# A change to a kernel

A Trainium2 kernel in raw Bass. Each change is traced through the code before it is run; then its result is given, and at the end why.

## The inputs

From the reference program:

~~~python
kernel_name = 'mk_conv_seq_d2_conv_nchw16_375fdd'
_drawn_inputs = setup_inputs
def setup_inputs(seed: int = 0):
    np.random.seed(seed)
    _w = jnp.asarray
    def _rec_inputs():
        import jax
        import jax.numpy as jnp
        _gk = jax.random.key(seed)
        x = -0.000125 + 0.9999 * jax.random.normal(jax.random.fold_in(_gk, 1), (32, 16, 256, 256), jnp.float32)
        return x
    x = _rec_inputs()
    def _L0_conv_setup():
        import jax, jax.numpy as jnp
        import numpy as np
        C = 16
        HID = 128
        B, H, W = (32, 256, 256)
        key = jax.random.key(seed)
        ks = jax.random.split(key, 6)
        x = jax.random.normal(ks[0], (B, C, H, W), dtype=jnp.float32)
        conv_w = jax.random.normal(ks[1], (C, C, 3, 3), dtype=jnp.float32) * (1.0 / np.sqrt(C * 9))
        w1 = jax.random.normal(ks[2], (HID, C), dtype=jnp.float32) * (1.0 / np.sqrt(C))
        b1 = jax.random.normal(ks[3], (HID,), dtype=jnp.float32) * 0.01
        w2 = jax.random.normal(ks[4], (C, HID), dtype=jnp.float32) * (1.0 / np.sqrt(HID))
        b2 = jax.random.normal(ks[5], (C,), dtype=jnp.float32) * 0.01
        return {'x': x, 'conv_w': conv_w, 'w1': w1, 'b1': b1, 'w2': w2, 'b2': b2}
    _L0_conv_all = _L0_conv_setup()
    _L0_conv_in = {k: v for k, v in _L0_conv_all.items() if k in ('conv_w', 'w1', 'b1', 'w2', 'b2', )}
    del _L0_conv_all
    def _L1_conv_setup():
        import jax, jax.numpy as jnp
        import numpy as np
        def _conv2d_same(x, w, b):
            y = jax.lax.conv_general_dilated(x, w, window_strides=(1, 1), padding=((1, 1), (1, 1)), dimension_numbers=('NCHW', 'OIHW', 'NCHW'))
            return y + b[None, :, None, None]
        key = jax.random.key(seed)
        ks = jax.random.split(key, 5)
        B, C, H, W = (16, 16, 512, 512)
        K = 3
        bound = float(np.sqrt(1.0 / (C * K * K)))
        x = jax.random.normal(ks[0], (B, C, H, W), dtype=jnp.float32)
        w1 = jax.random.uniform(ks[1], (C, C, K, K), minval=-bound, maxval=bound, dtype=jnp.float32)
        b1 = jax.random.uniform(ks[2], (C,), minval=-bound, maxval=bound, dtype=jnp.float32)
        w2 = jax.random.uniform(ks[3], (C, C, K, K), minval=-bound, maxval=bound, dtype=jnp.float32)
        b2 = jax.random.uniform(ks[4], (C,), minval=-bound, maxval=bound, dtype=jnp.float32)
        return {'x': x, 'w1': w1, 'b1': b1, 'w2': w2, 'b2': b2}
    _L1_conv_all = _L1_conv_setup()
    _L1_conv_in = {k: v for k, v in _L1_conv_all.items() if k in ('w1', 'b1', 'w2', 'b2', )}
    del _L1_conv_all
    return {
        "x": x,
        "L0_conv_conv_w": _L0_conv_in["conv_w"],
        "L0_conv_w1": _L0_conv_in["w1"],
        "L0_conv_b1": _L0_conv_in["b1"],
        "L0_conv_w2": _L0_conv_in["w2"],
        "L0_conv_b2": _L0_conv_in["b2"],
        "L1_conv_w1": _L1_conv_in["w1"],
        "L1_conv_b1": _L1_conv_in["b1"],
        "L1_conv_w2": _L1_conv_in["w2"],
        "L1_conv_b2": _L1_conv_in["b2"],
    }
def setup_inputs(seed=0):
    import zlib
    import numpy as np
    out = dict(_drawn_inputs(seed))
    spreads = {}
    factors = {'L0_conv_b1': 8.0, 'L0_conv_b2': 7.696, 'L1_conv_b1': 4.333}
    for name, (base, spread) in spreads.items():
        noise = np.random.default_rng([zlib.crc32(name.encode()), seed]).standard_normal(out[name].shape)
        drawn = base * np.exp(spread * noise) if base else spread * noise
        out[name] = jnp.asarray(drawn.astype(out[name].dtype))
    for name, factor in factors.items():
        out[name] = (out[name] * factor).astype(out[name].dtype)
    return out
~~~

## The kernel

This version passes the check below.

~~~python
import numpy as np
import concourse.bass as bass
import concourse.mybir as mybir
from contextlib import ExitStack
IMAGES, CH, H, W = 32, 16, 256, 256
HID = 128
SIDE = 2
PAIRS = IMAGES // SIDE
ROWS = 6
PITCH = H + 2
STEPS = PAIRS * PITCH // ROWS
WP = W + 2
QUAD = 32
P = 128
TAPS = 3
NEW = ROWS * CH
STACKED = 4
assert PITCH % ROWS == 0 and STEPS % 2 == 0
def build_program(nc, xt, conv0_w, conv1_w, conv2_w, mix1_w, mix2_w, mix1_b, x1_b, c1_b, out_b,
                  x1_mask, c1_mask, out):
    f32, f32r = mybir.dt.float32, mybir.dt.float32r
    ALU, ACT = mybir.AluOpType, mybir.ActivationFunctionType
    with ExitStack() as ctx:
        def sbuf(name, shape, dt=f32):
            return ctx.enter_context(nc.sbuf_tensor(name, shape, dt))
        def sem(name):
            return ctx.enter_context(nc.semaphore(name))
        conv0 = sbuf("conv0", [P, TAPS, NEW])
        conv1 = sbuf("conv1", [P, TAPS, NEW])
        conv2 = sbuf("conv2", [P, TAPS, P])
        mix1_raw = sbuf("mix1_raw", [P, ROWS, HID])
        mix1_hi = sbuf("mix1_hi", [P, ROWS, HID], f32r)
        mix1_lo = sbuf("mix1_lo", [P, ROWS, HID], f32r)
        mix2 = sbuf("mix2", [P, 2, QUAD])
        mix1_bias = sbuf("mix1_bias", [P, 1])
        x1_bias = sbuf("x1_bias", [P, 1])
        c1_bias = sbuf("c1_bias", [P, 1])
        out_bias = sbuf("out_bias", [P, 1])
        x1_keep = sbuf("x1_keep", [P, STEPS])
        c1_keep = sbuf("c1_keep", [P, STEPS])
        x1_bias_at = sbuf("x1_bias_at", [P, STEPS])
        c1_bias_at = sbuf("c1_bias_at", [P, STEPS])
        x_in = [sbuf(f"x_in{i}", [P, SIDE, WP]) for i in range(2)]
        x_b = [sbuf(f"x_b{i}", [NEW, SIDE, W]) for i in range(2)]
        stack_a = sbuf("stack_a", [P, SIDE * W], f32r)
        stack_b = sbuf("stack_b", [P, SIDE * W], f32r)
        hid = sbuf("hid", [P, ROWS, SIDE * W])
        x1 = [sbuf(f"x1_{i}", [P, SIDE, WP]) for i in range(2)]
        c1 = [sbuf(f"c1_{i}", [P, SIDE, WP]) for i in range(2)]
        out_sb = [sbuf(f"out_sb{i}", [P, SIDE, W]) for i in range(2)]
        y_ps = ctx.enter_context(nc.psum_tensor("y_ps", [P, SIDE * W], f32))
        h_ps = [ctx.enter_context(nc.psum_tensor(f"h_ps{i}", [P, 2, SIDE * W], f32)) for i in range(2)]
        upd_ps = ctx.enter_context(nc.psum_tensor("upd_ps", [P, SIDE * W], f32))
        c1_ps = ctx.enter_context(nc.psum_tensor("c1_ps", [P, SIDE * W], f32))
        c2_ps = ctx.enter_context(nc.psum_tensor("c2_ps", [P, SIDE * W], f32))
        weights_loaded = sem("weights_loaded")
        x_loaded = [sem(f"x_loaded{i}") for i in range(2)]
        stored = [sem(f"stored{i}") for i in range(2)]
        cleared = sem("cleared")
        mix1_split = sem("mix1_split")
        tables_ready = sem("tables_ready")
        y_done = sem("y_done")
        y_hi = sem("y_hi")
        y_lo = sem("y_lo")
        h_done = sem("h_done")
        relu_act = sem("relu_act")
        relu_dve = sem("relu_dve")
        upd_done = sem("upd_done")
        xb_ready = sem("xb_ready")
        x1_ready = sem("x1_ready")
        c1_done = sem("c1_done")
        c1_main = sem("c1_main")
        c1_carry = sem("c1_carry")
        c2_done = sem("c2_done")
        out_ready = sem("out_ready")
        LOADS = 11
        block = ctx.enter_context(nc.Block())
        PEELED = 3
        LOOPS = (STEPS - 1 - PEELED) // 2
        def steps(engine, step, first=0, last=True):
            for t in range(first, PEELED):
                step(t, t % 2, t // 2)
            with engine.Fori(0, LOOPS) as j:
                step(2 * j + PEELED, 1, j + PEELED // 2)
                step(2 * j + PEELED + 1, 0, j + PEELED // 2 + 1)
            if last:
                step(STEPS - 1, 1, (STEPS - 1) // 2)
        def after(t, n):
            return not isinstance(t, int) or t > n
        @block.sync
        def _(sp):
            def load_x(t, b):
                first = t * NEW
                edges = xt[bass.ds(first, 8 * CH), :].rearrange("(r c) w -> r c w", c=CH)[0:8:7]
                sp.dma_start(x_in[b][NEW:P].rearrange("p s w -> p (s w)"),
                             edges).then_inc(x_loaded[b], 16)
                sp.dma_start(x_in[b][0:NEW].rearrange("p s w -> p (s w)"),
                             xt[bass.ds(first + CH, NEW), :]).then_inc(x_loaded[b], 16)
            def store_out(t, b):
                sp.dma_start(out[bass.ds(t * NEW, QUAD), :],
                             out_sb[b][NEW:P].rearrange("p s w -> p (s w)")).then_inc(stored[b], 16)
                sp.dma_start(out[bass.ds(t * NEW + QUAD, NEW - QUAD), :],
                             out_sb[b][0:NEW - QUAD].rearrange("p s w -> p (s w)")).then_inc(stored[b], 16)
            load_x(0, 0)
            for dst, src in ((conv0, conv0_w), (conv1, conv1_w), (conv2, conv2_w), (mix1_raw, mix1_w),
                             (mix2, mix2_w), (mix1_bias, mix1_b), (x1_bias, x1_b), (c1_bias, c1_b),
                             (out_bias, out_b), (x1_keep, x1_mask), (c1_keep, c1_mask)):
                sp.dma_start(dst[:], src).then_inc(weights_loaded, 16)
            load_x(1, 1)
            def step(t, b, half):
                sp.wait_ge(y_done, t)
                sp.wait_ge(xb_ready, t)
                load_x(t + 1, 1 - b)
                sp.wait_ge(out_ready, t)
                store_out(t - 1, 1 - b)
            steps(sp, step, first=1, last=False)
            for t in (STEPS - 1, STEPS):
                sp.wait_ge(out_ready, t)
                store_out(t - 1, (t - 1) % 2)
            for b in range(2):
                sp.wait_ge(stored[b], 32 * (STEPS // 2))
        @block.gpsimd
        def _(pool):
            for tile in (*x1, *c1, stack_a, stack_b):
                view = tile[:] if tile.dtype == f32 else tile[:].bitcast(f32)
                nc.gpsimd.memset(view, 0.0).then_inc(cleared, 1)
        @block.tensor
        def _(pe):
            def conv(ps, weights, src, outs):
                for tap in range(TAPS):
                    last = nc.tensor.matmul(ps[0:outs, :], weights[:, tap, :], src[:, :, tap:tap + W],
                                            start=(tap == 0), stop=(tap == TAPS - 1))
                return last
            def step(t, b, half):
                pe.wait_ge(x_loaded[b], half * 32 + 32)
                if after(t, 0):
                    pe.wait_ge(y_lo, t)
                conv(y_ps, conv0, x_in[b], NEW).then_inc(y_done, 1)
                if after(t, 0):
                    pe.wait_ge(x1_ready, t)
                    if after(t, 1):
                        pe.wait_ge(c1_carry, t - 1)
                    conv(c1_ps, conv1, x1[1 - b], NEW).then_inc(c1_done, 1)
                pe.wait_ge(y_lo, t + 1)
                if not after(t, 0):
                    pe.wait_ge(mix1_split, 2)
                for pair in range(ROWS // 2):
                    if pair == 2:
                        pe.wait_ge(relu_act, 2 * t + 1)
                    elif pair == 1 and after(t, 0):
                        pe.wait_ge(relu_act, 2 * t)
                    elif pair == 0 and after(t, 0):
                        pe.wait_ge(relu_dve, t)
                    for k in range(2):
                        row = 2 * pair + k
                        stack = stack_a if row < STACKED else stack_b
                        dst = h_ps[(pair + b) % 2][:, k, :]
                        nc.tensor.matmul(dst, mix1_hi[:, row, :], stack[:], start=True, stop=False)
                        last = nc.tensor.matmul(dst, mix1_lo[:, row, :], stack[:], start=False, stop=True)
                    last.then_inc(h_done, 1)
                if after(t, 0):
                    pe.wait_ge(c1_main, t)
                    if after(t, 1):
                        pe.wait_ge(out_ready, t - 1)
                    conv(c2_ps, conv2, c1[1 - b], P).then_inc(c2_done, 1)
                pe.wait_ge(relu_act, 2 * t + 2)
                pe.wait_ge(relu_dve, t + 1)
                for k in range(2):
                    for pair in range(ROWS // 2):
                        q = QUAD * pair
                        last = nc.tensor.matmul(upd_ps[q:q + QUAD, :], mix2[:, k, :], hid[:, 2 * pair + k, :],
                                                start=(k == 0), stop=(k == 1))
                last.then_inc(upd_done, 1)
            pe.wait_ge(weights_loaded, 16 * LOADS)
            steps(pe, step)
            pe.wait_ge(x1_ready, STEPS)
            pe.wait_ge(c1_carry, STEPS - 1)
            conv(c1_ps, conv1, x1[1], NEW).then_inc(c1_done, 1)
            pe.wait_ge(c1_main, STEPS)
            pe.wait_ge(out_ready, STEPS - 1)
            conv(c2_ps, conv2, c1[1], P).then_inc(c2_done, 1)
        @block.scalar
        def _(act):
            def c1_of(t, b):
                at = t - 1
                act.wait_ge(c1_done, t)
                if after(t, 1):
                    act.wait_ge(c2_done, t - 1)
                nc.scalar.activation(c1[1 - b][0:NEW, :, 1:1 + W], wide(c1_ps[0:NEW, :]), ACT.Relu,
                                     bias=c1_bias_at[0:NEW, bass.ds(at, 1)],
                                     scale=c1_keep[0:NEW, bass.ds(at, 1)]).then_inc(c1_main, 1)
            def carry_of(t, b):
                at = t - 1
                nc.scalar.activation(c1[b][NEW:P, :, 1:1 + W], wide(c1_ps[NEW - QUAD:NEW, :]), ACT.Relu,
                                     bias=c1_bias_at[NEW - QUAD:NEW, bass.ds(at, 1)],
                                     scale=c1_keep[NEW - QUAD:NEW, bass.ds(at, 1)]).then_inc(c1_carry, 1)
            def relu(t, pair, b):
                act.wait_ge(h_done, 3 * t + pair + 1)
                nc.scalar.activation(hid[:, 2 * pair:2 * pair + 2, :], h_ps[(pair + b) % 2][:], ACT.Relu,
                                     bias=mix1_bias[:, 0:1]).then_inc(relu_act, 1)
            def step(t, b, half):
                act.wait_ge(y_done, t + 1)
                if after(t, 0):
                    act.wait_ge(h_done, 3 * t)
                nc.scalar.copy(stack_a[0:64, :], y_ps[0:64, :]).then_inc(y_hi, 1)
                nc.scalar.copy(stack_b[64:96, :], y_ps[64:96, :]).then_inc(y_hi, 1)
                act.wait_ge(x_loaded[b], half * 32 + 32)
                if after(t, 0):
                    act.wait_ge(x1_ready, t)
                nc.scalar.activation(x_b[b][:], x_in[b][0:NEW, :, 1:1 + W], ACT.Identity,
                                     bias=x1_bias_at[0:NEW, bass.ds(t, 1)]).then_inc(xb_ready, 1)
                if after(t, 0):
                    c1_of(t, b)
                if after(t, 0):
                    act.wait_ge(upd_done, t)
                relu(t, 0, b)
                if after(t, 0):
                    carry_of(t, b)
                relu(t, 2, b)
            act.wait_ge(cleared, 6)
            act.wait_ge(tables_ready, 2)
            steps(act, step)
            c1_of(STEPS, 0)
        @block.vector
        def _(dve):
            def out_of(t, b, half_before):
                dve.wait_ge(c2_done, t)
                if after(t, 2):
                    dve.wait_ge(stored[1 - b], half_before * 32)
                nc.vector.scalar_tensor_tensor(out_sb[1 - b][:], wide(c2_ps[:]), out_bias[:, 0:1],
                                               x1[1 - b][:, :, 1:1 + W], ALU.add, ALU.add
                                               ).then_inc(out_ready, 1)
            def step(t, b, half):
                dve.wait_ge(y_hi, 2 * t + 2)
                nc.vector.tensor_tensor(stack_a[64:128, :], y_ps[0:64, :], stack_a[0:64, :].bitcast(f32),
                                        ALU.subtract)
                nc.vector.tensor_tensor(stack_b[96:128, :], y_ps[64:96, :], stack_b[64:96, :].bitcast(f32),
                                        ALU.subtract).then_inc(y_lo, 1)
                dve.wait_ge(h_done, 3 * t + 2)
                if after(t, 0):
                    dve.wait_ge(upd_done, t)
                nc.vector.tensor_scalar(hid[:, 2:4, :], h_ps[(1 + b) % 2][:], mix1_bias[:, 0:1], 0.0,
                                        ALU.add, ALU.max).then_inc(relu_dve, 1)
                if after(t, 0):
                    out_of(t, b, half if b else half - 1)
                dve.wait_ge(upd_done, t + 1)
                dve.wait_ge(xb_ready, t + 1)
                if after(t, 0):
                    dve.wait_ge(c1_done, t)
                    dve.wait_ge(out_ready, t)
                nc.vector.scalar_tensor_tensor(x1[b][0:NEW, :, 1:1 + W], wide(upd_ps[0:NEW, :]),
                                               x1_keep[0:NEW, bass.ds(t, 1)], x_b[b][:],
                                               ALU.mult, ALU.add)
                nc.vector.scalar_tensor_tensor(x1[1 - b][NEW:P, :, 1:1 + W], wide(upd_ps[NEW - QUAD:NEW, :]),
                                               x1_keep[NEW - QUAD:NEW, bass.ds(t, 1)], x_b[b][NEW - QUAD:NEW],
                                               ALU.mult, ALU.add).then_inc(x1_ready, 1)
            dve.wait_ge(weights_loaded, 16 * LOADS)
            nc.vector.tensor_copy(mix1_hi[:], mix1_raw[:]).then_inc(mix1_split, 1)
            dve.wait_ge(mix1_split, 1)
            nc.vector.tensor_tensor(mix1_lo[:], mix1_raw[:], mix1_hi[:].bitcast(f32),
                                    ALU.subtract).then_inc(mix1_split, 1)
            nc.vector.tensor_scalar(x1_bias_at[:], x1_keep[:], x1_bias[:, 0:1], None, ALU.mult
                                    ).then_inc(tables_ready, 1)
            nc.vector.tensor_scalar(c1_bias_at[:], c1_keep[:], c1_bias[:, 0:1], None, ALU.mult
                                    ).then_inc(tables_ready, 1)
            steps(dve, step)
            out_of(STEPS, 0, STEPS // 2 - 1)
def wide(ap):
    return ap.rearrange("p (s w) -> p s w", s=SIDE)
def banded(w, rows_in, rows_out, places):
    m = np.zeros((P, TAPS, places * CH), w.dtype)
    for i, ri in enumerate(rows_in):
        for o, ro in rows_out.items():
            if 0 <= ri - ro + 1 < 3:
                m[i * CH:(i + 1) * CH, :, o * CH:(o + 1) * CH] = w[:, :, ri - ro + 1, :].transpose(1, 2, 0)
    return m
def kernel(x, L0_conv_conv_w, L0_conv_w1, L0_conv_b1, L0_conv_w2, L0_conv_b2,
           L1_conv_w1, L1_conv_b1, L1_conv_w2, L1_conv_b2):
    import concourse.bacc as bacc
    from concourse.bass_utils import run_bass_kernel_spmd
    f = np.float32
    x, cw, w1, b1, w2, b2, d1, e1, d2, e2 = (np.asarray(a) for a in (
        x, L0_conv_conv_w, L0_conv_w1, L0_conv_b1, L0_conv_w2, L0_conv_b2,
        L1_conv_w1, L1_conv_b1, L1_conv_w2, L1_conv_b2))
    tall = np.zeros((1 + PAIRS * PITCH + 8, CH, SIDE, WP), f)
    body = tall[1:1 + PAIRS * PITCH].reshape(PAIRS, PITCH, CH, SIDE, WP)
    body[:, :H, :, :, 1:1 + W] = x.reshape(PAIRS, SIDE, CH, H, W).transpose(0, 3, 2, 1, 4)
    w1t = w1.T
    mix1 = np.zeros((P, ROWS, HID), f)
    for r in range(ROWS):
        for at in ((r * CH, 64 + r * CH) if r < STACKED else (r * CH, QUAD + r * CH)):
            mix1[at:at + CH, r] = w1t
    mix2 = np.zeros((P, 2, QUAD), f)
    for k in range(2):
        mix2[:, k, k * CH:(k + 1) * CH] = w2.T
    inside = np.arange(STEPS * ROWS).reshape(STEPS, ROWS) % PITCH
    x1_mask = np.zeros((P, STEPS), f)
    x1_mask[:NEW] = np.repeat((inside < H).T, CH, 0)
    inside = (np.arange(STEPS * ROWS).reshape(STEPS, ROWS) - 1) % PITCH
    c1_mask = np.zeros((P, STEPS), f)
    c1_mask[:NEW] = np.repeat((inside < H).T, CH, 0)
    arrays = {
        "xt": tall.reshape(-1, SIDE * WP),
        "conv0_w": banded(cw, (0, 1, 2, 3, 4, 5, -1, 6), {i: i for i in range(ROWS)}, ROWS),
        "conv1_w": banded(d1, (0, 1, 2, 3, 4, 5, -2, -1), {i: i - 1 for i in range(ROWS)}, ROWS),
        "conv2_w": banded(d2, (-1, 0, 1, 2, 3, 4, -3, -2), {0: 0, 1: 1, 2: 2, 3: 3, 6: -2, 7: -1}, 8),
        "mix1_w": mix1, "mix2_w": mix2,
        "mix1_b": b1.reshape(P, 1),
        "x1_b": np.tile(b2, 8).reshape(P, 1), "c1_b": np.tile(e1, 8).reshape(P, 1),
        "out_b": np.tile(e2, 8).reshape(P, 1),
        "x1_mask": x1_mask, "c1_mask": c1_mask,
    }
    nc = bacc.Bacc("TRN2", target_bir_lowering=False, num_devices=1)
    args = {}
    for name, a in arrays.items():
        arrays[name] = a = np.ascontiguousarray(a)
        args[name] = nc.dram_tensor(name, a.shape, mybir.dt.from_np(a.dtype), kind="ExternalInput").ap()
    out = nc.dram_tensor("out", (STEPS * NEW, SIDE * W), mybir.dt.float32, kind="ExternalOutput").ap()
    build_program(nc, out=out, **args)
    r = run_bass_kernel_spmd(nc, [arrays], core_ids=[0])
    got = np.asarray(r.results[0]["out"]).reshape(STEPS * ROWS, CH, SIDE, W)
    got = got.reshape(PAIRS, PITCH, CH, SIDE, W)[:, 2:].transpose(0, 3, 2, 1, 4)
    return np.ascontiguousarray(got).reshape(IMAGES, CH, H, W)
~~~

## The check

Each version is built for the chip and then run in the instruction-level simulator with its race detector on. The run must end, and the outputs must be finite and agree with the reference within bounds. A version can fail by a data race, a semaphore race, a deadlock, NaN or inf, wrong values, a read of memory that it has not written, or a refusal by the build. The simulator fills memory that was never written with NaN and refuses most reads of bytes that still belong to an earlier tile.

## Change 1, to the kernel above

~~~diff
--- before.py
+++ after.py
@@ -5,17 +5,22 @@
 IMAGES, CH, H, W = 32, 16, 256, 256
 HID = 128
 SIDE = 2
+COLS = SIDE * W
 PAIRS = IMAGES // SIDE
 ROWS = 6
 PITCH = H + 2
-STEPS = PAIRS * PITCH // ROWS
+BLOCKS = PAIRS * PITCH // ROWS
 WP = W + 2
 QUAD = 32
 P = 128
 TAPS = 3
 NEW = ROWS * CH
-STACKED = 4
-assert PITCH % ROWS == 0 and STEPS % 2 == 0
+DUOS = ROWS // 2
+Y_AT = (64, 96, 0)
+LAG = 4
+RING = 4
+PEELED = 2 * RING
+assert PITCH % ROWS == 0 and BLOCKS % RING == 0
 def build_program(nc, xt, conv0_w, conv1_w, conv2_w, mix1_w, mix2_w, mix1_b, x1_b, c1_b, out_b,
                   x1_mask, c1_mask, out):
     f32, f32r = mybir.dt.float32, mybir.dt.float32r
@@ -23,40 +28,43 @@
     with ExitStack() as ctx:
         def sbuf(name, shape, dt=f32):
             return ctx.enter_context(nc.sbuf_tensor(name, shape, dt))
+        def psum(name, shape):
+            return ctx.enter_context(nc.psum_tensor(name, shape, f32))
         def sem(name):
             return ctx.enter_context(nc.semaphore(name))
-        conv0 = sbuf("conv0", [P, TAPS, NEW])
-        conv1 = sbuf("conv1", [P, TAPS, NEW])
+        conv0 = sbuf("conv0", [P, TAPS, P])
+        conv1 = sbuf("conv1", [P, TAPS, P])
         conv2 = sbuf("conv2", [P, TAPS, P])
-        mix1_raw = sbuf("mix1_raw", [P, ROWS, HID])
-        mix1_hi = sbuf("mix1_hi", [P, ROWS, HID], f32r)
-        mix1_lo = sbuf("mix1_lo", [P, ROWS, HID], f32r)
+        mix1_raw = sbuf("mix1_raw", [P, 2, HID])
+        mix1_hi = sbuf("mix1_hi", [P, 2, HID], f32r)
+        mix1 = sbuf("mix1", [P, 2, HID], f32r)
         mix2 = sbuf("mix2", [P, 2, QUAD])
         mix1_bias = sbuf("mix1_bias", [P, 1])
         x1_bias = sbuf("x1_bias", [P, 1])
         c1_bias = sbuf("c1_bias", [P, 1])
         out_bias = sbuf("out_bias", [P, 1])
-        x1_keep = sbuf("x1_keep", [P, STEPS])
-        c1_keep = sbuf("c1_keep", [P, STEPS])
-        x1_bias_at = sbuf("x1_bias_at", [P, STEPS])
-        c1_bias_at = sbuf("c1_bias_at", [P, STEPS])
-        x_in = [sbuf(f"x_in{i}", [P, SIDE, WP]) for i in range(2)]
+        x1_keep = sbuf("x1_keep", [P, BLOCKS])
+        c1_keep = sbuf("c1_keep", [P, BLOCKS])
+        x1_bias_at = sbuf("x1_bias_at", [P, BLOCKS])
+        c1_bias_at = sbuf("c1_bias_at", [P, BLOCKS])
+        x_in = [sbuf(f"x_in{i}", [P, SIDE, WP]) for i in range(RING)]
         x_b = [sbuf(f"x_b{i}", [NEW, SIDE, W]) for i in range(2)]
-        stack_a = sbuf("stack_a", [P, SIDE * W], f32r)
-        stack_b = sbuf("stack_b", [P, SIDE * W], f32r)
-        hid = sbuf("hid", [P, ROWS, SIDE * W])
-        x1 = [sbuf(f"x1_{i}", [P, SIDE, WP]) for i in range(2)]
+        y_parts = [sbuf(f"y_parts{i}", [P, DUOS, COLS], f32r) for i in range(2)]
+        hid = sbuf("hid", [P, ROWS, COLS])
+        x1 = [sbuf(f"x1_{i}", [P, SIDE, WP]) for i in range(RING)]
         c1 = [sbuf(f"c1_{i}", [P, SIDE, WP]) for i in range(2)]
         out_sb = [sbuf(f"out_sb{i}", [P, SIDE, W]) for i in range(2)]
-        y_ps = ctx.enter_context(nc.psum_tensor("y_ps", [P, SIDE * W], f32))
-        h_ps = [ctx.enter_context(nc.psum_tensor(f"h_ps{i}", [P, 2, SIDE * W], f32)) for i in range(2)]
-        upd_ps = ctx.enter_context(nc.psum_tensor("upd_ps", [P, SIDE * W], f32))
-        c1_ps = ctx.enter_context(nc.psum_tensor("c1_ps", [P, SIDE * W], f32))
-        c2_ps = ctx.enter_context(nc.psum_tensor("c2_ps", [P, SIDE * W], f32))
+        y_ps = psum("y_ps", [P, COLS])
+        h_ps = [psum(f"h_ps{i}", [P, 2, COLS]) for i in range(2)]
+        upd_ps = psum("upd_ps", [P, COLS])
+        c1_ps = psum("c1_ps", [P, COLS])
+        c2_ps = psum("c2_ps", [P, COLS])
         weights_loaded = sem("weights_loaded")
-        x_loaded = [sem(f"x_loaded{i}") for i in range(2)]
+        x_loaded = [sem(f"x_loaded{i}") for i in range(RING)]
+        y_doubled = [sem(f"y_doubled{i}") for i in range(2)]
         stored = [sem(f"stored{i}") for i in range(2)]
         cleared = sem("cleared")
+        unused_set = sem("unused_set")
         mix1_split = sem("mix1_split")
         tables_ready = sem("tables_ready")
         y_done = sem("y_done")
@@ -69,209 +77,243 @@
         xb_ready = sem("xb_ready")
         x1_ready = sem("x1_ready")
         c1_done = sem("c1_done")
-        c1_main = sem("c1_main")
-        c1_carry = sem("c1_carry")
+        c1_new = sem("c1_new")
+        c1_ready = sem("c1_ready")
         c2_done = sem("c2_done")
         out_ready = sem("out_ready")
         LOADS = 11
         block = ctx.enter_context(nc.Block())
-        PEELED = 3
-        LOOPS = (STEPS - 1 - PEELED) // 2
-        def steps(engine, step, first=0, last=True):
-            for t in range(first, PEELED):
-                step(t, t % 2, t // 2)
-            with engine.Fori(0, LOOPS) as j:
-                step(2 * j + PEELED, 1, j + PEELED // 2)
-                step(2 * j + PEELED + 1, 0, j + PEELED // 2 + 1)
-            if last:
-                step(STEPS - 1, 1, (STEPS - 1) // 2)
-        def after(t, n):
-            return not isinstance(t, int) or t > n
+        def exists(n):
+            return not isinstance(n, int) or 0 <= n < BLOCKS
+        def uses(rnd, k, m):
+            return RING // m * rnd + k // m
+        def steps(engine, step):
+            for k in range(PEELED):
+                step(0, k)
+            with engine.Fori(PEELED // RING, BLOCKS // RING - 1) as rnd:
+                for k in range(RING):
+                    step(rnd, k)
+            for k in range(BLOCKS - RING, BLOCKS + LAG):
+                step(0, k)
         @block.sync
         def _(sp):
-            def load_x(t, b):
-                first = t * NEW
+            def load_x(n, b):
+                first = n * NEW
                 edges = xt[bass.ds(first, 8 * CH), :].rearrange("(r c) w -> r c w", c=CH)[0:8:7]
+                sp.dma_start(x_in[b][0:NEW].rearrange("p s w -> p (s w)"),
+                             xt[bass.ds(first + CH, NEW), :]).then_inc(x_loaded[b], 16)
                 sp.dma_start(x_in[b][NEW:P].rearrange("p s w -> p (s w)"),
                              edges).then_inc(x_loaded[b], 16)
-                sp.dma_start(x_in[b][0:NEW].rearrange("p s w -> p (s w)"),
-                             xt[bass.ds(first + CH, NEW), :]).then_inc(x_loaded[b], 16)
-            def store_out(t, b):
-                sp.dma_start(out[bass.ds(t * NEW, QUAD), :],
-                             out_sb[b][NEW:P].rearrange("p s w -> p (s w)")).then_inc(stored[b], 16)
-                sp.dma_start(out[bass.ds(t * NEW + QUAD, NEW - QUAD), :],
-                             out_sb[b][0:NEW - QUAD].rearrange("p s w -> p (s w)")).then_inc(stored[b], 16)
+            def step(rnd, k):
+                t = RING * rnd + k
+                if exists(t):
+                    sp.wait_ge(y_lo, DUOS * (t + 1))
+                    if exists(t - 2):
+                        sp.wait_ge(h_done, DUOS * (t - 1))
+                    sp.dma_start(y_parts[k % 2][64:P].bitcast(f32),
+                                 y_parts[k % 2][0:64].bitcast(f32)).then_inc(y_doubled[k % 2], 16)
+                if exists(t + 2) and exists(t - 2):
+                    sp.wait_ge(xb_ready, t - 1)
+                    load_x(t + 2, (k + 2) % RING)
+                if exists(t - LAG):
+                    sp.wait_ge(out_ready, t - LAG + 1)
+                    first, b = (t - LAG) * NEW, k % 2
+                    sp.dma_start(out[bass.ds(first, QUAD), :],
+                                 out_sb[b][NEW:P].rearrange("p s w -> p (s w)")).then_inc(stored[b], 16)
+                    sp.dma_start(out[bass.ds(first + QUAD, NEW - QUAD), :],
+                                 out_sb[b][0:NEW - QUAD].rearrange("p s w -> p (s w)")).then_inc(stored[b], 16)
             load_x(0, 0)
-            for dst, src in ((conv0, conv0_w), (conv1, conv1_w), (conv2, conv2_w), (mix1_raw, mix1_w),
+            for dst, src in ((conv0, conv0_w), (mix1_raw, mix1_w), (conv1, conv1_w), (conv2, conv2_w),
                              (mix2, mix2_w), (mix1_bias, mix1_b), (x1_bias, x1_b), (c1_bias, c1_b),
                              (out_bias, out_b), (x1_keep, x1_mask), (c1_keep, c1_mask)):
                 sp.dma_start(dst[:], src).then_inc(weights_loaded, 16)
-            load_x(1, 1)
-            def step(t, b, half):
-                sp.wait_ge(y_done, t)
-                sp.wait_ge(xb_ready, t)
-                load_x(t + 1, 1 - b)
-                sp.wait_ge(out_ready, t)
-                store_out(t - 1, 1 - b)
-            steps(sp, step, first=1, last=False)
-            for t in (STEPS - 1, STEPS):
-                sp.wait_ge(out_ready, t)
-                store_out(t - 1, (t - 1) % 2)
+            for n in range(1, RING):
+                load_x(n, n)
+            steps(sp, step)
             for b in range(2):
-                sp.wait_ge(stored[b], 32 * (STEPS // 2))
+                sp.wait_ge(stored[b], 32 * (BLOCKS // 2))
         @block.gpsimd
         def _(pool):
-            for tile in (*x1, *c1, stack_a, stack_b):
-                view = tile[:] if tile.dtype == f32 else tile[:].bitcast(f32)
-                nc.gpsimd.memset(view, 0.0).then_inc(cleared, 1)
+            for tile in (*x1, *c1):
+                nc.gpsimd.memset(tile[:], 0.0).then_inc(cleared, 1)
         @block.tensor
         def _(pe):
-            def conv(ps, weights, src, outs):
-                for tap in range(TAPS):
-                    last = nc.tensor.matmul(ps[0:outs, :], weights[:, tap, :], src[:, :, tap:tap + W],
+            def step(rnd, k):
+                t = RING * rnd + k
+                n_y, n_h, n_upd, n_c1, n_c2 = t, t - 1, t - 2, t - 3, t - 4
+                def product(ps, q, weights, src, tap):
+                    rows = slice(QUAD * q, QUAD * (q + 1))
+                    return nc.tensor.matmul(ps[rows, :], weights[:, tap, rows], src[:, :, tap:tap + W],
                                             start=(tap == 0), stop=(tap == TAPS - 1))
-                return last
-            def step(t, b, half):
-                pe.wait_ge(x_loaded[b], half * 32 + 32)
-                if after(t, 0):
-                    pe.wait_ge(y_lo, t)
-                conv(y_ps, conv0, x_in[b], NEW).then_inc(y_done, 1)
-                if after(t, 0):
-                    pe.wait_ge(x1_ready, t)
-                    if after(t, 1):
-                        pe.wait_ge(c1_carry, t - 1)
-                    conv(c1_ps, conv1, x1[1 - b], NEW).then_inc(c1_done, 1)
-                pe.wait_ge(y_lo, t + 1)
-                if not after(t, 0):
-                    pe.wait_ge(mix1_split, 2)
-                for pair in range(ROWS // 2):
-                    if pair == 2:
-                        pe.wait_ge(relu_act, 2 * t + 1)
-                    elif pair == 1 and after(t, 0):
-                        pe.wait_ge(relu_act, 2 * t)
-                    elif pair == 0 and after(t, 0):
-                        pe.wait_ge(relu_dve, t)
-                    for k in range(2):
-                        row = 2 * pair + k
-                        stack = stack_a if row < STACKED else stack_b
-                        dst = h_ps[(pair + b) % 2][:, k, :]
-                        nc.tensor.matmul(dst, mix1_hi[:, row, :], stack[:], start=True, stop=False)
-                        last = nc.tensor.matmul(dst, mix1_lo[:, row, :], stack[:], start=False, stop=True)
-                    last.then_inc(h_done, 1)
-                if after(t, 0):
-                    pe.wait_ge(c1_main, t)
-                    if after(t, 1):
-                        pe.wait_ge(out_ready, t - 1)
-                    conv(c2_ps, conv2, c1[1 - b], P).then_inc(c2_done, 1)
-                pe.wait_ge(relu_act, 2 * t + 2)
-                pe.wait_ge(relu_dve, t + 1)
-                for k in range(2):
-                    for pair in range(ROWS // 2):
-                        q = QUAD * pair
-                        last = nc.tensor.matmul(upd_ps[q:q + QUAD, :], mix2[:, k, :], hid[:, 2 * pair + k, :],
-                                                start=(k == 0), stop=(k == 1))
-                last.then_inc(upd_done, 1)
+                def y(q, tap):
+                    if exists(n_y):
+                        return product(y_ps, q, conv0, x_in[k % RING], tap)
+                def upd(q, row):
+                    if exists(n_upd):
+                        return nc.tensor.matmul(upd_ps[QUAD * q:QUAD * (q + 1), :], mix2[:, row, :],
+                                                hid[:, 2 * q + row, :], start=(row == 0), stop=(row == 1))
+                def c1_(q, tap):
+                    if exists(n_c1):
+                        return product(c1_ps, q, conv1, x1[(k - 3) % RING], tap)
+                def c2_(q, tap):
+                    if exists(n_c2):
+                        return product(c2_ps, q, conv2, c1[k % 2], tap)
+                def hidden(duo):
+                    if exists(n_h):
+                        for row in range(2):
+                            last = nc.tensor.matmul(h_ps[(duo + k - 1) % 2][:, row, :], mix1[:, row, :],
+                                                    y_parts[(k - 1) % 2][:, duo, :], start=True, stop=True)
+                        last.then_inc(h_done, 1)
+                if exists(n_y):
+                    pe.wait_ge(x_loaded[k % RING], 32 * uses(rnd, k, RING) + 32)
+                    if exists(n_y - 1):
+                        pe.wait_ge(y_lo, DUOS * n_y)
+                if exists(n_upd):
+                    pe.wait_ge(relu_act, 2 * (n_upd + 1))
+                    pe.wait_ge(relu_dve, n_upd + 1)
+                    if exists(n_upd - 1):
+                        pe.wait_ge(x1_ready, n_upd)
+                for i in range(2):
+                    y(0, i), upd(1, i), y(2, i), y(3, i)
+                if exists(n_c1):
+                    pe.wait_ge(x1_ready, n_c1 + 1)
+                    if exists(n_c1 - 1):
+                        pe.wait_ge(c1_new, n_c1)
+                y(0, 2), c1_(1, 0), y(2, 2)
+                if exists(n_y):
+                    y(3, 2).then_inc(y_done, 1)
+                if exists(n_h):
+                    pe.wait_ge(y_doubled[(k - 1) % 2], 16 * uses(rnd, k - 1, 2) + 16)
+                    if exists(n_h - 1):
+                        pe.wait_ge(relu_dve, n_h)
+                        pe.wait_ge(relu_act, 2 * n_h)
+                hidden(0)
+                hidden(1)
+                upd(0, 0), c1_(1, 1), upd(2, 0), c1_(3, 0)
+                upd(0, 1), c1_(1, 2)
+                if exists(n_upd):
+                    upd(2, 1).then_inc(upd_done, 1)
+                c1_(3, 1)
+                if exists(n_c2):
+                    pe.wait_ge(c1_ready, n_c2 + 1)
+                    if exists(n_c2 - 1):
+                        pe.wait_ge(out_ready, n_c2)
+                c2_(0, 0), c2_(1, 0), c1_(2, 0), c1_(3, 2)
+                if exists(n_h):
+                    pe.wait_ge(relu_act, 2 * n_h + 1)
+                hidden(2)
+                c2_(0, 1), c2_(1, 1), c1_(2, 1), c2_(3, 0)
+                c2_(0, 2), c2_(1, 2)
+                if exists(n_c1):
+                    c1_(2, 2).then_inc(c1_done, 1)
+                c2_(3, 1)
+                if exists(n_c2):
+                    c2_(3, 2).then_inc(c2_done, 1)
             pe.wait_ge(weights_loaded, 16 * LOADS)
+            pe.wait_ge(mix1_split, 3)
+            pe.wait_ge(unused_set, 2)
             steps(pe, step)
-            pe.wait_ge(x1_ready, STEPS)
-            pe.wait_ge(c1_carry, STEPS - 1)
-            conv(c1_ps, conv1, x1[1], NEW).then_inc(c1_done, 1)
-            pe.wait_ge(c1_main, STEPS)
-            pe.wait_ge(out_ready, STEPS - 1)
-            conv(c2_ps, conv2, c1[1], P).then_inc(c2_done, 1)
         @block.scalar
         def _(act):
-            def c1_of(t, b):
-                at = t - 1
-                act.wait_ge(c1_done, t)
-                if after(t, 1):
-                    act.wait_ge(c2_done, t - 1)
-                nc.scalar.activation(c1[1 - b][0:NEW, :, 1:1 + W], wide(c1_ps[0:NEW, :]), ACT.Relu,
-                                     bias=c1_bias_at[0:NEW, bass.ds(at, 1)],
-                                     scale=c1_keep[0:NEW, bass.ds(at, 1)]).then_inc(c1_main, 1)
-            def carry_of(t, b):
-                at = t - 1
-                nc.scalar.activation(c1[b][NEW:P, :, 1:1 + W], wide(c1_ps[NEW - QUAD:NEW, :]), ACT.Relu,
-                                     bias=c1_bias_at[NEW - QUAD:NEW, bass.ds(at, 1)],
-                                     scale=c1_keep[NEW - QUAD:NEW, bass.ds(at, 1)]).then_inc(c1_carry, 1)
-            def relu(t, pair, b):
-                act.wait_ge(h_done, 3 * t + pair + 1)
-                nc.scalar.activation(hid[:, 2 * pair:2 * pair + 2, :], h_ps[(pair + b) % 2][:], ACT.Relu,
+            def relu_hidden(n, duo, bank):
+                act.wait_ge(h_done, DUOS * n + duo + 1)
+                nc.scalar.activation(hid[:, 2 * duo:2 * duo + 2, :], h_ps[bank][:], ACT.Relu,
                                      bias=mix1_bias[:, 0:1]).then_inc(relu_act, 1)
-            def step(t, b, half):
-                act.wait_ge(y_done, t + 1)
-                if after(t, 0):
-                    act.wait_ge(h_done, 3 * t)
-                nc.scalar.copy(stack_a[0:64, :], y_ps[0:64, :]).then_inc(y_hi, 1)
-                nc.scalar.copy(stack_b[64:96, :], y_ps[64:96, :]).then_inc(y_hi, 1)
-                act.wait_ge(x_loaded[b], half * 32 + 32)
-                if after(t, 0):
-                    act.wait_ge(x1_ready, t)
-                nc.scalar.activation(x_b[b][:], x_in[b][0:NEW, :, 1:1 + W], ACT.Identity,
-                                     bias=x1_bias_at[0:NEW, bass.ds(t, 1)]).then_inc(xb_ready, 1)
-                if after(t, 0):
-                    c1_of(t, b)
-                if after(t, 0):
-                    act.wait_ge(upd_done, t)
-                relu(t, 0, b)
-                if after(t, 0):
-                    carry_of(t, b)
-                relu(t, 2, b)
-            act.wait_ge(cleared, 6)
+            def step(rnd, k):
+                t = RING * rnd + k
+                if exists(t):
+                    act.wait_ge(y_done, t + 1)
+                    if exists(t - 2):
+                        act.wait_ge(h_done, DUOS * (t - 1))
+                    for duo, at in enumerate(Y_AT):
+                        nc.scalar.copy(y_parts[k % 2][0:QUAD, duo, :], y_ps[at:at + QUAD, :]).then_inc(y_hi, 1)
+                n = t - 1
+                if exists(n):
+                    if exists(n - 1):
+                        act.wait_ge(upd_done, n)
+                    relu_hidden(n, 0, (k - 1) % 2)
+                n = t - 2
+                if exists(n):
+                    act.wait_ge(x_loaded[(k - 2) % RING], 32 * uses(rnd, k - 2, RING) + 32)
+                    if exists(n - 2):
+                        act.wait_ge(x1_ready, n - 1)
+                    nc.scalar.activation(x_b[k % 2][:], x_in[(k - 2) % RING][0:NEW, :, 1:1 + W], ACT.Identity,
+                                         bias=x1_bias_at[0:NEW, bass.ds(n, 1)]).then_inc(xb_ready, 1)
+                n = t - 1
+                if exists(n):
+                    relu_hidden(n, 2, (k - 1) % 2)
+                n = t - 3
+                if exists(n):
+                    act.wait_ge(c1_done, n + 1)
+                    if exists(n - 2):
+                        act.wait_ge(c2_done, n - 1)
+                    nc.scalar.activation(c1[(k - 3) % 2][:, :, 1:1 + W], wide(c1_ps[:]), ACT.Relu,
+                                         bias=c1_bias_at[:, bass.ds(n, 1)],
+                                         scale=c1_keep[:, bass.ds(n, 1)]).then_inc(c1_new, 1)
+                    act.wait_ge(c1_new, n + 1)
+                    nc.scalar.copy(c1[(k - 3) % 2][0:QUAD, :, 1:1 + W],
+                                   c1[(k - 4) % 2][NEW:P, :, 1:1 + W]).then_inc(c1_ready, 1)
+            act.wait_ge(cleared, RING + 2)
+            act.wait_ge(unused_set, 2)
             act.wait_ge(tables_ready, 2)
             steps(act, step)
-            c1_of(STEPS, 0)
         @block.vector
         def _(dve):
-            def out_of(t, b, half_before):
-                dve.wait_ge(c2_done, t)
-                if after(t, 2):
-                    dve.wait_ge(stored[1 - b], half_before * 32)
-                nc.vector.scalar_tensor_tensor(out_sb[1 - b][:], wide(c2_ps[:]), out_bias[:, 0:1],
-                                               x1[1 - b][:, :, 1:1 + W], ALU.add, ALU.add
-                                               ).then_inc(out_ready, 1)
-            def step(t, b, half):
-                dve.wait_ge(y_hi, 2 * t + 2)
-                nc.vector.tensor_tensor(stack_a[64:128, :], y_ps[0:64, :], stack_a[0:64, :].bitcast(f32),
-                                        ALU.subtract)
-                nc.vector.tensor_tensor(stack_b[96:128, :], y_ps[64:96, :], stack_b[64:96, :].bitcast(f32),
-                                        ALU.subtract).then_inc(y_lo, 1)
-                dve.wait_ge(h_done, 3 * t + 2)
-                if after(t, 0):
-                    dve.wait_ge(upd_done, t)
-                nc.vector.tensor_scalar(hid[:, 2:4, :], h_ps[(1 + b) % 2][:], mix1_bias[:, 0:1], 0.0,
-                                        ALU.add, ALU.max).then_inc(relu_dve, 1)
-                if after(t, 0):
-                    out_of(t, b, half if b else half - 1)
-                dve.wait_ge(upd_done, t + 1)
-                dve.wait_ge(xb_ready, t + 1)
-                if after(t, 0):
-                    dve.wait_ge(c1_done, t)
-                    dve.wait_ge(out_ready, t)
-                nc.vector.scalar_tensor_tensor(x1[b][0:NEW, :, 1:1 + W], wide(upd_ps[0:NEW, :]),
-                                               x1_keep[0:NEW, bass.ds(t, 1)], x_b[b][:],
-                                               ALU.mult, ALU.add)
-                nc.vector.scalar_tensor_tensor(x1[1 - b][NEW:P, :, 1:1 + W], wide(upd_ps[NEW - QUAD:NEW, :]),
-                                               x1_keep[NEW - QUAD:NEW, bass.ds(t, 1)], x_b[b][NEW - QUAD:NEW],
-                                               ALU.mult, ALU.add).then_inc(x1_ready, 1)
+            def step(rnd, k):
+                t = RING * rnd + k
+                if exists(t):
+                    for duo, at in enumerate(Y_AT):
+                        dve.wait_ge(y_hi, DUOS * t + duo + 1)
+                        nc.vector.tensor_tensor(y_parts[k % 2][QUAD:64, duo, :], y_ps[at:at + QUAD, :],
+                                                y_parts[k % 2][0:QUAD, duo, :].bitcast(f32),
+                                                ALU.subtract).then_inc(y_lo, 1)
+                n = t - 1
+                if exists(n):
+                    dve.wait_ge(h_done, DUOS * n + 2)
+                    if exists(n - 1):
+                        dve.wait_ge(upd_done, n)
+                    nc.vector.tensor_scalar(hid[:, 2:4, :], h_ps[k % 2][:], mix1_bias[:, 0:1], 0.0,
+                                            ALU.add, ALU.max).then_inc(relu_dve, 1)
+                n = t - 2
+                if exists(n):
+                    dve.wait_ge(upd_done, n + 1)
+                    dve.wait_ge(xb_ready, n + 1)
+                    b, after = (k - 2) % RING, (k - 1) % RING
+                    nc.vector.scalar_tensor_tensor(x1[b][0:NEW, :, 1:1 + W], wide(upd_ps[0:NEW, :]),
+                                                   x1_keep[0:NEW, bass.ds(n, 1)], x_b[k % 2][:],
+                                                   ALU.mult, ALU.add)
+                    nc.vector.scalar_tensor_tensor(x1[after][NEW:P, :, 1:1 + W], wide(upd_ps[64:NEW, :]),
+                                                   x1_keep[64:NEW, bass.ds(n, 1)], x_b[k % 2][64:NEW],
+                                                   ALU.mult, ALU.add).then_inc(x1_ready, 1)
+                n = t - 4
+                if exists(n):
+                    dve.wait_ge(c2_done, n + 1)
+                    if exists(n - 2):
+                        dve.wait_ge(stored[k % 2], 32 * uses(rnd, k - 4, 2))
+                    nc.vector.scalar_tensor_tensor(out_sb[k % 2][:], wide(c2_ps[:]), out_bias[:, 0:1],
+                                                   x1[(k - 4) % RING][:, :, 1:1 + W],
+                                                   ALU.add, ALU.add).then_inc(out_ready, 1)
+            nc.vector.memset(c1_ps[0:QUAD, :], 0.0).then_inc(unused_set, 1)
+            nc.vector.memset(c2_ps[64:NEW, :], 0.0).then_inc(unused_set, 1)
             dve.wait_ge(weights_loaded, 16 * LOADS)
             nc.vector.tensor_copy(mix1_hi[:], mix1_raw[:]).then_inc(mix1_split, 1)
             dve.wait_ge(mix1_split, 1)
-            nc.vector.tensor_tensor(mix1_lo[:], mix1_raw[:], mix1_hi[:].bitcast(f32),
+            nc.vector.tensor_copy(mix1[0:64], mix1_hi[0:64].bitcast(f32)).then_inc(mix1_split, 1)
+            nc.vector.tensor_tensor(mix1[64:P], mix1_raw[64:P], mix1_hi[64:P].bitcast(f32),
                                     ALU.subtract).then_inc(mix1_split, 1)
             nc.vector.tensor_scalar(x1_bias_at[:], x1_keep[:], x1_bias[:, 0:1], None, ALU.mult
                                     ).then_inc(tables_ready, 1)
             nc.vector.tensor_scalar(c1_bias_at[:], c1_keep[:], c1_bias[:, 0:1], None, ALU.mult
                                     ).then_inc(tables_ready, 1)
+            dve.wait_ge(cleared, RING + 2)
             steps(dve, step)
-            out_of(STEPS, 0, STEPS // 2 - 1)
 def wide(ap):
     return ap.rearrange("p (s w) -> p s w", s=SIDE)
-def banded(w, rows_in, rows_out, places):
-    m = np.zeros((P, TAPS, places * CH), w.dtype)
+def banded(w, rows_in, rows_out):
+    m = np.zeros((P, TAPS, P), w.dtype)
     for i, ri in enumerate(rows_in):
-        for o, ro in rows_out.items():
-            if 0 <= ri - ro + 1 < 3:
+        for o, ro in enumerate(rows_out):
+            if ro is not None and 0 <= ri - ro + 1 < TAPS:
                 m[i * CH:(i + 1) * CH, :, o * CH:(o + 1) * CH] = w[:, :, ri - ro + 1, :].transpose(1, 2, 0)
     return m
 def kernel(x, L0_conv_conv_w, L0_conv_w1, L0_conv_b1, L0_conv_w2, L0_conv_b2,
@@ -285,25 +327,24 @@
     tall = np.zeros((1 + PAIRS * PITCH + 8, CH, SIDE, WP), f)
     body = tall[1:1 + PAIRS * PITCH].reshape(PAIRS, PITCH, CH, SIDE, WP)
     body[:, :H, :, :, 1:1 + W] = x.reshape(PAIRS, SIDE, CH, H, W).transpose(0, 3, 2, 1, 4)
-    w1t = w1.T
-    mix1 = np.zeros((P, ROWS, HID), f)
-    for r in range(ROWS):
-        for at in ((r * CH, 64 + r * CH) if r < STACKED else (r * CH, QUAD + r * CH)):
-            mix1[at:at + CH, r] = w1t
+    mix1 = np.zeros((P, 2, HID), f)
+    for at in range(0, P, QUAD):
+        for k in range(2):
+            mix1[at + k * CH:at + (k + 1) * CH, k] = w1.T
     mix2 = np.zeros((P, 2, QUAD), f)
     for k in range(2):
         mix2[:, k, k * CH:(k + 1) * CH] = w2.T
-    inside = np.arange(STEPS * ROWS).reshape(STEPS, ROWS) % PITCH
-    x1_mask = np.zeros((P, STEPS), f)
+    inside = np.arange(BLOCKS * ROWS).reshape(BLOCKS, ROWS) % PITCH
+    x1_mask = np.zeros((P, BLOCKS), f)
     x1_mask[:NEW] = np.repeat((inside < H).T, CH, 0)
-    inside = (np.arange(STEPS * ROWS).reshape(STEPS, ROWS) - 1) % PITCH
-    c1_mask = np.zeros((P, STEPS), f)
-    c1_mask[:NEW] = np.repeat((inside < H).T, CH, 0)
+    inside = (np.arange(BLOCKS * ROWS).reshape(BLOCKS, ROWS) - 1) % PITCH
+    c1_mask = np.zeros((P, BLOCKS), f)
+    c1_mask[QUAD:] = np.repeat((inside < H).T, CH, 0)
     arrays = {
         "xt": tall.reshape(-1, SIDE * WP),
-        "conv0_w": banded(cw, (0, 1, 2, 3, 4, 5, -1, 6), {i: i for i in range(ROWS)}, ROWS),
-        "conv1_w": banded(d1, (0, 1, 2, 3, 4, 5, -2, -1), {i: i - 1 for i in range(ROWS)}, ROWS),
-        "conv2_w": banded(d2, (-1, 0, 1, 2, 3, 4, -3, -2), {0: 0, 1: 1, 2: 2, 3: 3, 6: -2, 7: -1}, 8),
+        "conv0_w": banded(cw, (0, 1, 2, 3, 4, 5, -1, 6), (4, 5, None, None, 0, 1, 2, 3)),
+        "conv1_w": banded(d1, (0, 1, 2, 3, 4, 5, -2, -1), (None, None, -1, 0, 1, 2, 3, 4)),
+        "conv2_w": banded(d2, (-3, -2, -1, 0, 1, 2, 3, 4), (0, 1, 2, 3, None, None, -2, -1)),
         "mix1_w": mix1, "mix2_w": mix2,
         "mix1_b": b1.reshape(P, 1),
         "x1_b": np.tile(b2, 8).reshape(P, 1), "c1_b": np.tile(e1, 8).reshape(P, 1),
@@ -315,9 +356,9 @@
     for name, a in arrays.items():
         arrays[name] = a = np.ascontiguousarray(a)
         args[name] = nc.dram_tensor(name, a.shape, mybir.dt.from_np(a.dtype), kind="ExternalInput").ap()
-    out = nc.dram_tensor("out", (STEPS * NEW, SIDE * W), mybir.dt.float32, kind="ExternalOutput").ap()
+    out = nc.dram_tensor("out", (BLOCKS * NEW, COLS), mybir.dt.float32, kind="ExternalOutput").ap()
     build_program(nc, out=out, **args)
     r = run_bass_kernel_spmd(nc, [arrays], core_ids=[0])
-    got = np.asarray(r.results[0]["out"]).reshape(STEPS * ROWS, CH, SIDE, W)
+    got = np.asarray(r.results[0]["out"]).reshape(BLOCKS * ROWS, CH, SIDE, W)
     got = got.reshape(PAIRS, PITCH, CH, SIDE, W)[:, 2:].transpose(0, 3, 2, 1, 4)
     return np.ascontiguousarray(got).reshape(IMAGES, CH, H, W)
~~~

### Trace

1. Hunks in order.
   - Constants: `BLOCKS` (688), `Y_AT`, `LAG`, `RING`, `PEELED` = 8.
   - Tiles: conv0/conv1 widen to 128 columns; `mix1` replaces `mix1_lo`; `x_in` and `x1` become rings of 4; `y_parts` replaces the stacks.
   - Semaphores: `y_doubled`, `unused_set`, `c1_new`, `c1_ready`; `steps` is a rolled software pipeline.
   - SP: a doubling DMA, deeper loads, stores lagging by 4.
   - Pool: six memsets.
   - PE: quadrant matmuls for blocks t to t-4, interleaved.
   - ACT: y copies per duo, whole-tile c1 activation plus a carry copy.
   - DVE: per-duo subtraction, x1, out, two PSUM memsets.
   - Host: band orders, masks and mix1 layout.

2. PSUM space: y 1, h 4, upd 1, c1 1, c2 1, so 8 banks as before. SBUF growth is a few KiB per partition against a small total.

3. Loop coverage. Peeled steps are 0..7; `Fori(2, 171)` gives 8..683; the tail 684..691 lets `n_c2 = t - 4` reach 687. `uses(rnd, k-1, 2)` at k=0 is 2·rnd-1, which is (4·rnd-1)//2. `uses(rnd, k-2, RING)` at k=1 is rnd-1, correct for block 4·rnd-1. The indices hold.

4. Layout of y. conv0 outputs (4,5 | none | 0,1 | 2,3), and `Y_AT = (64, 96, 0)` picks duo 0 at 64, duo 1 at 96, duo 2 at 0. `y_parts` holds hi in 0:32, lo in 32:64, and a duplicate in 64:128. `mix1[0:64]` holds high weights and `mix1[64:P]` the remainders; each 32-row group has w1.T for row k. The sum covers all four hi/lo products.

5. c1 and c2. conv1 outputs -1..4 in partitions 32..127, and `c1_mask[QUAD:]` matches. Partitions 0..31 of `c1_ps` are read by the activation though no matmul writes them: `nc.vector.memset(c1_ps[0:QUAD, :], 0.0)` does, and ACT waits `unused_set` 2. `c2_ps[64:NEW]` is likewise set by DVE before its own read, with many waits between. The carry copy brings rows 3,4 of the previous block into 0..31 as -3,-2, matching conv2's inputs. For block 0 the other buffer is zero from Pool. Store rows -2,-1 come from 96:128 and 0..3 from 0:64, and `x1` has those rows in the same places.

6. Accumulation groups. Each `product` starts on tap 0 in its own 32-row quadrant; taps run 0,1,2 in each quadrant. The Trainium skill's PSUM page says `first_mm` clears bits by bank × quadrant, so interleaving quadrants is harmless. The incremented matmul comes last in each set: `y(3,2)`, `upd(2,1)`, `c1_(2,2)`, `c2_(3,2)`. The TensorE page has matmuls complete in order.

7. Does a y_ps read collide? DVE subtracts duo 0 (quadrant 2) after `y_hi` reaches 3t+1 while ACT may copy duo 1 (quadrant 3). The PSUM page allows two engines in different quadrants of one bank. PE rewrites only after `y_lo` ≥ 3t, by which time both readers have finished.

8. h_ps. Block n duo 0 uses buffer n%2, last read by DVE for block n-1 duo 1 (`relu_dve, n_h`). Duo 1 uses the other, last read by ACT (`relu_act, 2 * n_h`). Duo 2 waits `relu_act` 2n+1. Reader indices `(k - 1) % 2` and `k % 2` agree. `hid` rewrites wait `upd_done` n.

9. Doubling DMA. Block t waits `y_lo` 3(t+1), and `h_done` 3(t-1) frees the upper half from block t-2. ACT's rewrite also waits `h_done` 3(t-1), and PE reached that only after `y_doubled` of t-2 was full, so the DMA's reads are over. Each parity semaphore has one DMA in flight.

10. x ring. Block t+2 goes into the slot of t-2, after `xb_ready` t-1. ACT issued that x_b after `y_done`, which covers PE's reads as well. Loads 0..3 come initially, load 4 at t=2, load 687 at t=685. Stores: DVE waits `stored` 32·(n//2) before rewriting; the final wait is 32·344.

11. Deadlock, middle step t. PE's y needs `y_lo` 3t from DVE step t-1. Its hidden needs the doubling of t-1, issued in SP step t-1. SP step t-1 ends on `out_ready` for block t-5, whose c2 is in PE step t-1, before PE step t. `hidden(2)` needs ACT's duo 0, which needs `upd_done` t-1, incremented earlier in PE step t. c2 of t-4 needs `c1_ready` from ACT step t-1. ACT's c1 of t-3 needs `c1_done` from PE step t and `c2_done` from step t-1. Every edge points backward in the pipeline. At t=0 nothing but y is live.

12. c1 reuse. The activation and carry both write 0:32; `act.wait_ge(c1_new, n + 1)` orders them. The carry of n reads the buffer rewritten at n+1: that activation waits `c1_done` n+2, and PE passed `c1_ready` n+1 before `c1_(2, 2)`. Ordered.

13. x1 reuse. `x1[b][0:NEW]` of n replaces block n-4, whose out ran in DVE step n; PE saw its `out_ready` in step n+1, before `upd_done` of n. The edge write `x1[after][NEW:P]` of n hits the slot of block n-3, whose out DVE read in step n+1; the write is in step n+2. Do the waits cover it? PE's wait for that `out_ready` follows `upd(2, 1)` in step n+2, so no semaphore does; the removed `dve.wait_ge(out_ready, t)` used to.

14. Both accesses in step 13 are on DVE, and the read is issued first. The PSUM page calls VectorE's queue strict FIFO; the VectorE page warns about read-after-write, not about a later write overtaking an earlier read. Four other DVE instructions lie between, among them subtractions gated by fresh ACT copies. An actual overlap has no support here; only a detector that demands a semaphore for write-after-read on one engine would object.

15. New operands. The `mix1` subtraction has both SBUF inputs at 64; x_b and its scalar at 64 agree; the y subtraction has one SBUF and one PSUM input. The DMA goes SBUF to SBUF. Pool touches no PSUM. `mix1_split` 3, `tables_ready` 2 and `cleared` 6 match their increments.

16. Weighing: values, indices, waits and progress all trace through. The riskiest access is the edge write of x1 after the out read, closed by VectorE's in-order queue; next is the per-quadrant sharing of y_ps, closed by `y_hi` per duo. The forecast is a pass, with residual risk of a reported race.

Verdict before the run: it passes the check (chance of passing: 72 in 100).

### Result

The version failed with a data race.

~~~text
RaceCondition: Single-core race (core 0)
WRITE(x1_0) without proper synchronization with prior op READ(x1_0) which is DVE instruction #33, but this WRITE is only synchronized with DVE instructions through #32.
Prior Instruction I-1691 : DVE TensorScalarPtr wait:S[c2_done]>=1 out=[dt.float32@out_sb0_set:[[512, 128], [1, 512]]] in=[dt.float32@c2_ps_set:[[512, 128], [1, 512]], dt.float32@out_bias_set:[[1, 128], [1, 1]], dt.float32@x1_0_set+1:[[516, 128], [258, 2], [1, 256]]] op0=AluOpType.add reverse0=False op1=AluOpType.add reverse1=False apply_transpose=False is_tensor_scalar_addr=False is_scalar_tensor_tensor=True is_tensor_tensor_scan=False negate_second_output=False  update:S[out_ready]++1
Current Instruction I-1704 : DVE TensorScalarPtr out=[dt.float32@x1_0_set+49537:[[516, 32], [258, 2], [1, 256]]] in=[dt.float32@upd_ps_set+32768:[[512, 32], [1, 512]], dt.float32@x1_keep_set+44035:[[688, 32], [1, 1]], dt.float32@x_b1_set+32768:[[512, 32], [1, 512]]] op0=AluOpType.mult reverse0=False op1=AluOpType.add reverse1=False apply_transpose=False is_tensor_scalar_addr=False is_scalar_tensor_tensor=True is_tensor_tensor_scan=False negate_second_output=False  update:S[x1_ready]++1
~~~

## Trying a fix

Step 13 found this fault. The `c2_done` ≥ 1 reader is block 0's out. The writer starts at 49537 = 96·516 + 1, and its `x1_keep` column is 44035 − 64·688 = 3, block 3's edge write. Ordering through DVE #33 needs `out_ready` ≥ n - 2.

~~~diff
--- before.py
+++ after.py
@@ -279,4 +279,6 @@
                     dve.wait_ge(upd_done, n + 1)
                     dve.wait_ge(xb_ready, n + 1)
+                    if exists(n - 3):
+                        dve.wait_ge(out_ready, n - 2)
                     b, after = (k - 2) % RING, (k - 1) % RING
                     nc.vector.scalar_tensor_tensor(x1[b][0:NEW, :, 1:1 + W], wide(upd_ps[0:NEW, :]),
~~~

Before block n's edge write, the new wait counts the outs of blocks 0 to n - 3, so the read of that slot is complete. The last counted out stands in the preceding DVE step, so no circular wait arises. The other reuses on one engine (`c1`, `y_parts`, `hid`, `x_b`, `out_sb`) are already closed through other engines or, where the activation and carry both write `c1`, by ACT's own wait on `c1_new`. The remaining risk is a later race or wrong values, since the first run stopped early. Chance of passing: 88 in 100.

The patched version passed the check.

The run confirms that `out_ready` ≥ `n - 2` closes the reported pair, and that the check finds no later race, deadlock or wrong value; the patched version was not run on a chip. The patch cures the fault. DVE waits only for its own out of the preceding step. The main write, already ordered through PE, now stands behind that wait too. No part of the change is lost, and the printed code shows no second place to mend.

## Why change 1 failed

The rule comes from the message: a write needs proper synchronization with the earlier read of the same bytes, by a wait or an explicit drain, even when both are on DVE. Before the change, `dve.wait_ge(out_ready, t)` stood between the out read of `x1[1 - b]` and the edge write to the same tile.

By the VectorE page only the checker objects. The edge write's output starts at partition 96, while the output of the main x1 write directly before it starts at 0. Under the page's model the edge write is held until every earlier Vector instruction finishes, so the read ends before the write. The page calls this a model, and no chip run is shown.

The trace in hindsight. Step 14 went wrong; step 13 is true. Step 13 found that no semaphore covers the pair and named the removed wait. Step 14 then closed it with VectorE's in-order queue, and step 16 repeated that. Step 14 named a detector that would object, but neither step settled whether this race detector accepts queue order for a write after a read on one engine.

The printed code spoke against relying on queue order. The earlier kernel kept a DVE wait on `out_ready`, a semaphore that DVE itself increments, directly before its x1 writes. The changed ACT code does likewise with `act.wait_ge(c1_new, n + 1)`. The check states that the detector is on, so the uncovered pair should have decided the forecast. The patched version puts such a wait back and passes.

Step 14 also miscounts: five DVE instructions lie between, namely three subtractions, the hidden relu and the main x1 write. Step 2's growth of a few KiB is about 10.8 KiB per partition, which is harmless here.

To carry over. When a write reuses bytes that an earlier instruction on the same engine reads, trace whether a semaphore path carries the read's completion to the write, above all where a rewrite removes such a wait; this detector does not take DVE queue order as that path, even where the chip would be safe.
